# A change to a kernel

A Trainium2 kernel in Tile for eight cores. Each change is traced through the code before it is run; then its result is given, and at the end why.

## The inputs

From the reference program:

~~~python
kernel_name = 'mk_flamingo_gated_d1_seqx_r2_3557a7'
~~~

The reference program's inputs, by name, type and shape, before any split over the cores:

~~~text
x: bfloat16 [16, 512, 512]
ctx_1024: bfloat16 [16, 512, 512]
g_xattn: bfloat16 [1]
g_ffn: bfloat16 [1]
L0_xattn_Wq: bfloat16 [512, 1024]
L0_xattn_Wk: bfloat16 [512, 1024]
L0_xattn_Wv: bfloat16 [512, 1024]
L0_xattn_Wo: bfloat16 [1024, 512]
L0_ffn_W_r: bfloat16 [512, 512]
L0_ffn_W_k: bfloat16 [512, 512]
L0_ffn_W_v: bfloat16 [512, 512]
L0_ffn_mu_r: bfloat16 [512]
L0_ffn_mu_k: bfloat16 [512]
~~~

## The kernel

This version passes the check below.

~~~python
from concourse import mybir
import concourse.bass as bass
from concourse.libnrt import PhysicalAddress, get_dma_mask_from_physical, logical_to_physical_core_id
F32 = mybir.dt.float32
BF = mybir.dt.bfloat16
I32 = mybir.dt.int32
AF = mybir.ActivationFunctionType
ALU = mybir.AluOpType
B = 2
S = 512
D = 512
H = 16
NP = 8
VW = 66
EPS = 1e-5
CLAMP = 60.0
SUM_LO, SUM_HI = 1e-18, 1e25
def input_shard_spec():
    ax = ("core_a", "core_b", "hbm")
    return {"x": (ax, None, None), "ctx_1024": (ax, None, None)}
def kernel(tc, ins, outs):
    nc = tc.nc
    out = outs[0]
    x_d, c_d = ins["x"], ins["ctx_1024"]
    groups = [list(range(8))]
    with (
        tc.sbuf_pool(name="const", bufs=1) as cst,
        tc.sbuf_pool(name="work", bufs=2) as wk,
        tc.sbuf_pool(name="recv", bufs=1) as rp,
        tc.psum_pool(name="ps_s", bufs=2) as ps_s,
        tc.psum_pool(name="ps_m", bufs=2) as ps_m,
        tc.psum_pool(name="ps_o", bufs=1) as ps_o,
        tc.psum_pool(name="ps_t", bufs=1) as ps_t,
    ):
        x_sb = [cst.tile([128, 4, D], BF, name=f"x{b}") for b in range(B)]
        c_sb = [wk.tile([128, 4, D], BF, name="raw", bufs=3) for b in range(B)]
        wq = cst.tile([128, 4, 1024], BF, name="wq")
        wk_ = cst.tile([128, 4, 1024], BF, name="wk_")
        wv = cst.tile([128, 4, 1024], BF, name="wv")
        wo = cst.tile([128, 8, D], BF, name="wo")
        wfrT = cst.tile([128, 4, 4, 128], BF, name="wfrT")
        wfkT = cst.tile([128, 4, 4, 128], BF, name="wfkT")
        wfvT = cst.tile([128, 4, 4, 128], BF, name="wfvT")
        def load_act(dst, src, b, lo=0, hi=4):
            nc.sync.dma_start(out=dst[:, lo:hi, :],
                              in_=src[b].rearrange("(t p) d -> p t d", p=128)[:, lo:hi, :])
        def load_w(dst, name, lo=None, hi=None):
            src = ins[name].rearrange("(c p) n -> p c n", p=128)
            if lo is None:
                nc.sync.dma_start(out=dst[:], in_=src)
            else:
                nc.sync.dma_start(out=dst[:, :, lo:hi], in_=src[:, :, lo:hi])
        load_act(c_sb[0], c_d, 0, 0, 2)
        load_act(c_sb[0], c_d, 0, 2, 4)
        load_w(wk_, "L0_xattn_Wk", 0, 256)
        load_act(x_sb[0], x_d, 0)
        load_w(wk_, "L0_xattn_Wk", 256, 512)
        load_w(wq, "L0_xattn_Wq", 0, 512)
        load_w(wv, "L0_xattn_Wv", 0, 512)
        load_w(wk_, "L0_xattn_Wk", 512, 1024)
        load_w(wq, "L0_xattn_Wq", 512, 1024)
        load_w(wv, "L0_xattn_Wv", 512, 1024)
        mu = cst.tile([128, 2, 4], BF, name="mu")
        g_raw = cst.tile([128, 2], BF, name="g_raw")
        wfk = wk.tile([128, 4, D], BF, name="raw", bufs=3)
        load_w(wfk, "L0_ffn_W_k")
        load_act(c_sb[1], c_d, 1)
        load_act(x_sb[1], x_d, 1)
        load_w(wo, "L0_xattn_Wo")
        nc.sync.dma_start(out=mu[:, 0, :], in_=ins["L0_ffn_mu_r"].rearrange("(c p) -> p c", p=128))
        nc.sync.dma_start(out=mu[:, 1, :], in_=ins["L0_ffn_mu_k"].rearrange("(c p) -> p c", p=128))
        nc.sync.dma_start(out=g_raw[:, 0:1], in_=ins["g_xattn"][:].partition_broadcast(128))
        nc.sync.dma_start(out=g_raw[:, 1:2], in_=ins["g_ffn"][:].partition_broadcast(128))
        wfr = wk.tile([128, 4, D], BF, name="raw", bufs=3)
        load_w(wfr, "L0_ffn_W_r")
        wfv = wk.tile([128, 4, D], BF, name="raw", bufs=3)
        load_w(wfv, "L0_ffn_W_v")
        ident = cst.tile([128, 128], BF, name="ident")
        nc.gpsimd.memset(ident[:], 1.0)
        nc.gpsimd.affine_select(ident[:], ident[:], [[-1, 128]], ALU.is_equal, 0.0,
                                base=0, channel_multiplier=1)
        power = cst.tile([128, 4], F32, name="power")
        nc.gpsimd.memset(power[:], -0.5)
        vaug = [cst.tile([128, 4, H, VW], BF, name=f"vaug{b}") for b in range(B)]
        nc.gpsimd.memset(vaug[0][:, :, :, 64:66], 1.0)
        band = cst.tile([128, 2, 384], BF, name="band")
        nc.gpsimd.memset(band[:], 8.0 * CLAMP)
        for lo, sgn in ((0, -1), (256, 1)):
            blk = band[:, :, lo:lo + 128]
            nc.gpsimd.affine_select(blk, blk, [[0, 2], [sgn, 128]], ALU.is_ge, -16384.0,
                                    base=0, channel_multiplier=-sgn)
        nc.gpsimd.memset(vaug[1][:, :, :, 64:66], 1.0)
        every = [rp.tile([128, 7, D], BF, name=f"every{i}") for i in range(3)]
        every += [rp.tile([128, 7, D // 2], BF, name=f"half{i}") for i in range(2)]
        for e in every:
            nc.gpsimd.memset(e[:].rearrange("p r d -> p (r d)").bitcast(F32), 0.0)
        ones = cst.tile([128, 128], BF, name="ones")
        nc.gpsimd.memset(ones[:], 1.0)
        flags = cst.tile([128, 8, 4], F32, name="flags")
        flag = cst.tile([128, 1], I32, name="flag")
        mub = cst.tile([128, 2, 4, 128], BF, name="mub")
        gt = cst.tile([128, 2], F32, name="gt")
        mu32 = cst.tile([128, 4], F32, name="mu32")
        rcs = cst.tile([128, 32, 4], F32, name="rcs")
        def small_consts():
            nc.scalar.activation(gt[:], g_raw[:], AF.Tanh)
            nc.gpsimd.tensor_scalar(gt[:, 1:2], gt[:, 1:2], 0.5, None, ALU.mult)
            for p in range(3, NP):
                nc.gpsimd.tensor_scalar(wo[:, p, :], wo[:, p, :], gt[:, 0:1], None, ALU.mult)
            nc.gpsimd.tensor_copy(mu32[:], mu[:, 0, :])
            nc.gpsimd.tensor_copy(mub[:], mu[:].unsqueeze(3).to_broadcast([128, 2, 4, 128]))
        def gate_ops():
            for p in range(3):
                yield nc.vector.tensor_scalar(wo[:, p, :], wo[:, p, :], gt[:, 0:1], None, ALU.mult)
        def rstd_ops(var, n, res):
            h = wk.tile([128, n], F32, name=f"nv{n}", bufs=3)
            y = wk.tile([128, n], F32, name=f"ny{n}", bufs=4)
            res.append(y)
            nc.gpsimd.tensor_scalar(h[:], var, EPS, None, ALU.add)
            yield nc.gpsimd.tensor_tensor(y[:], h[:], power[:, 0:n], ALU.pow)
        def transpose_block(dst, src, on_act=False, wide=False):
            if wide:
                pt = ps_m.tile([128, 512], F32, name="pm")[:].bitcast(BF)
            else:
                pt = ps_t.tile([128, 512], BF, name="pt")
            for c in range(4):
                nc.tensor.transpose(pt[:, c * 128:(c + 1) * 128], src[:, c * 128:(c + 1) * 128], ident[:])
            res = pt[:, 0:512].rearrange("p (c t) -> p c t", c=4)
            if on_act:
                nc.scalar.activation(dst, res, AF.Copy)
            else:
                nc.vector.tensor_copy(dst, res)
        def stats(mv, src):
            st = wk.tile([128, 6], F32, name="st")
            nc.vector.bn_stats(st[:], src)
            nc.vector.bn_aggr(mv, st[:])
        cT = [None] * B
        xnT = [None] * B
        def flip_many(dst, srcs, pt, act, scale=None):
            for k, src in enumerate(srcs):
                for c in range(4):
                    o = k * 512 + c * 128
                    nc.tensor.transpose(pt[:, o:o + 128], src[:, c * 128:(c + 1) * 128], ident[:])
            n = len(srcs)
            res = pt.rearrange("p (t c q) -> p t c q", t=n, c=4)
            if act:
                nc.scalar.activation(dst[:, 0:act], res[:, 0:act], AF.Copy, scale=1.0 if scale is None else scale)
            if act < n:
                nc.vector.tensor_copy(dst[:, act:n], res[:, act:n])
        def flip_pair(dst, srcs, act, scale=None):
            pt = ps_m.tile([128, 512], F32, name="pm")[:].bitcast(BF)
            flip_many(dst, srcs, pt, act, scale)
        def prep_c(b, t):
            if cT[b] is None:
                cT[b] = wk.tile([128, 4, 4, 128], BF, name="cT")
            flip_pair(cT[b][:, t:t + 2], [c_sb[b][:, t + k, :] for k in range(2)], 2)
        mv4 = {}
        def prep_x_ops(b, t, g=2):
            mv = wk.tile([128, g, 2], F32, name=f"mv{g}", bufs=2)
            sts = []
            for k in range(g):
                st = wk.tile([128, 6], F32, name="st", bufs=4)
                yield nc.vector.bn_stats(st[:], x_sb[b][:, t + k, :])
                sts.append(st)
            for k in range(g):
                yield nc.vector.bn_aggr(mv[:, k, :], sts[k][:])
            res = []
            for k in range(0, g, 2):
                mvs[b, t + k] = (mv[:, k:k + 2, :], res, k)
            yield from rstd_ops(mv[:, :, 1], g, res)
        mvs = {}
        def norm_x_ops(b, t):
            mv, (rs,), o = mvs[b, t]
            xn = wk.tile([128, 2, D], BF, name="xn2")
            mvs[b, t] = xn
            for k in range(2):
                yield nc.vector.tensor_scalar(xn[:, k, :], x_sb[b][:, t + k, :], mv[:, k, 0:1], rs[:, o + k:o + k + 1],
                                              ALU.subtract, ALU.mult)
        def prep_x(b, t, act=1):
            if xnT[b] is None:
                xnT[b] = wk.tile([128, 4, 4, 128], BF, name="xnT")
            xn = mvs.pop((b, t))
            flip_pair(xnT[b][:, t:t + 2], [xn[:, k, :] for k in range(2)], act)
        def transpose_weight(raw, dst, t, scale=None, act=2):
            flip_pair(dst[:, t:t + 2], [raw[:, t + k, :] for k in range(2)], act, scale)
        def proj_v(b, t, n):
            pm = ps_m.tile([128, 512], F32, name="pm")
            for c in range(4):
                nc.tensor.matmul(pm[:], lhsT=cT[b][:, t, c, :],
                                 rhs=wv[:, c, n * 512:(n + 1) * 512], start=c == 0, stop=c == 3)
            nc.scalar.activation(vaug[b][:, t, n * 8:(n + 1) * 8, 0:64],
                                 pm[:].rearrange("p (h d) -> p h d", h=8), AF.Copy)
        kT, qT = {}, {}
        def proj(dst, nm, w, src, b, p):
            pm = ps_m.tile([128, 512], F32, name="pm")
            for c in range(4):
                nc.tensor.matmul(pm[:].rearrange("p (t q) -> p t q", t=4), lhsT=w[:, c, p * 128:(p + 1) * 128],
                                 rhs=src[b][:, :, c, :],
                                 start=c == 0, stop=c == 3)
            t = wk.tile([128, S], BF, name=nm, bufs=12)
            nc.scalar.activation(t[:], pm[:], AF.Copy)
            dst[b, p] = t
        def proj_k(b, p):
            proj(kT, "kT", wk_, cT, b, p)
        def proj_q(b, p):
            proj(qT, "qT", wq, xnT, b, p)
        def kblocks(i):
            return [j for j in (i - 1, i, i + 1) if 0 <= j < 4]
        def scores(b, i, p):
            js = kblocks(i)
            w = 128 * len(js)
            k, q = kT[b, p], qT[b, p]
            sp = ps_s.tile([128, 2, 512], F32, name="sp")
            for n, j in enumerate(js):
                for h in range(2):
                    nc.tensor.matmul(sp[:, h, n * 128:(n + 1) * 128],
                                     lhsT=k[64 * h:64 * h + 64, j * 128:(j + 1) * 128],
                                     rhs=q[64 * h:64 * h + 64, i * 128:(i + 1) * 128], start=True, stop=True)
            return sp
        def clamp(b, i, p, sp):
            w = 128 * len(kblocks(i))
            sc = wk.tile([128, 2, 384], F32, name="sc", bufs=3)
            off = 128 if i == 0 else 0
            nc.vector.scalar_tensor_tensor(sc[:, :, 0:w], sp[:, :, 0:w], -8.0 * CLAMP,
                                           band[:, :, off:off + w], ALU.max, ALU.min)
            return sc
        def expo(b, i, p, sc):
            w = 128 * len(kblocks(i))
            PT = wk.tile([128, 2, 384], BF, name="PT", bufs=4)
            nc.scalar.activation(PT[:, :, 0:w], sc[:, :, 0:w], AF.Exp, scale=0.125)
            return PT
        ons, pos, ots = {}, {}, {}
        def attend(b, i, p, PT):
            js = kblocks(i)
            r = b * 4 + i
            if p == 0:
                ons[r] = wk.tile([128, 1024], BF, name="on", bufs=2)
            if p % 2 == 0:
                pos[r] = ps_o.tile([128, 4, 65], F32, name="po")
            po = pos[r]
            for h in range(2):
                for n, j in enumerate(js):
                    nc.tensor.matmul(po[:, 2 * (p % 2) + h, :], lhsT=PT[:, h, n * 128:(n + 1) * 128],
                                     rhs=vaug[b][:, j, 2 * p + h, 0:65],
                                     start=n == 0, stop=n == len(js) - 1)
        def recip(b, i, p):
            r = b * 4 + i
            nc.vector.reciprocal(rcs[:, r * 4 + p // 2, :].unsqueeze(2), pos[r][:, :, 64:65])
        def scale(b, i, p):
            r = b * 4 + i
            g = p // 2
            rc = rcs[:, r * 4 + g, :].unsqueeze(2)
            nc.vector.tensor_tensor(ons[r][:, g * 256:(g + 1) * 256].rearrange("p (h d) -> p h d", h=4),
                                    pos[r][:, :, 0:64], rc.to_broadcast([128, 4, 64]), ALU.mult)
        def flip_on(r, half):
            if half == 0:
                ots[r] = wk.tile([128, 8, 128], BF, name="ot", bufs=2)
            transpose_block(ots[r][:, 4 * half:4 * half + 4, :], ons[r][:, 512 * half:512 * half + 512], on_act=True)
        x1s = {}
        x2T = {}
        mixed, kss, sgs = {}, {}, {}
        def out_proj(b, t, part=(0, 8)):
            r = b * 4 + t
            if part[0] == 0:
                pms[r] = ps_m.tile([128, 512], F32, name="pm")
            for p in range(*part):
                nc.tensor.matmul(pms[r][:], lhsT=ots[r][:, p, :], rhs=wo[:, p, :],
                                 start=p == 0, stop=p == NP - 1)
        pms, xns = {}, {}
        def norm2_ops(b, t):
            r = b * 4 + t
            x1 = wk.tile([128, D], F32, name="x1", bufs=3)
            x1s[r] = x1
            yield nc.vector.tensor_tensor(x1[:], pms.pop(r)[:], x_sb[b][:, t, :], ALU.add)
            st = wk.tile([128, 6], F32, name="st", bufs=4)
            yield nc.vector.bn_stats(st[:], x1[:])
            mv = wk.tile([128, 2], F32, name="mv1", bufs=4)
            yield nc.vector.bn_aggr(mv[:], st[:])
            res = []
            yield from rstd_ops(mv[:, 1:2], 1, res)
            xn = wk.tile([128, D], BF, name="xn", bufs=2)
            xns[r] = xn
            yield nc.vector.tensor_scalar(xn[:], x1[:], mv[:, 0:1], res[0][:], ALU.subtract, ALU.mult)
        def turn(b, t):
            r = b * 4 + t
            x2 = wk.tile([128, 4, 130], BF, name="x2T", bufs=2)
            if t == 0:
                nc.gpsimd.memset(x2[:, :, 0:2], 0.0)
            else:
                nc.vector.tensor_copy(x2[:, :, 0:2], x2T[r - 1][:, :, 128:130])
            transpose_block(x2[:, :, 2:130], xns.pop(r)[:], on_act=True, wide=r >= 4)
            x2T[r] = x2
        def mix_ops(b, t):
            r = b * 4 + t
            cur = x2T[r][:, :, 2:130]
            prv = x2T[r][:, :, 1:129]
            df = wk.tile([128, 4, 128], BF, name="df", bufs=2)
            yield nc.vector.tensor_tensor(df[:], cur, prv, ALU.subtract)
            xr = wk.tile([128, 4, 128], BF, name="xr", bufs=2)
            xk = wk.tile([128, 4, 128], BF, name="xk", bufs=2)
            if r >= 5:
                yield nc.vector.tensor_tensor(xk[:], df[:], mub[:, 1], ALU.mult)
                yield nc.vector.tensor_tensor(xk[:], xk[:], prv, ALU.add)
            else:
                nc.gpsimd.tensor_tensor(xk[:], df[:], mub[:, 1], ALU.mult)
                nc.gpsimd.tensor_tensor(xk[:], xk[:], prv, ALU.add)
            nc.gpsimd.tensor_tensor(xr[:], df[:], mub[:, 0], ALU.mult)
            nc.gpsimd.tensor_tensor(xr[:], xr[:], prv, ALU.add)
            mixed[r] = (xr, xk)
        def ffn_k(b, t):
            xr, xk = mixed[b * 4 + t]
            pk = ps_m.tile([128, 512], F32, name="pm")
            for n in range(4):
                for c in range(4):
                    nc.tensor.matmul(pk[:, n * 128:(n + 1) * 128], lhsT=wfkT[:, n, c, :],
                                     rhs=xk[:, c, :], start=c == 0, stop=c == 3)
            ks = wk.tile([128, 512], BF, name="ks")
            ka = wk.tile([128, 512], F32, name="ka", bufs=1)
            nc.scalar.activation(ka[:], pk[:], AF.Relu)
            nc.scalar.activation(ks[:], ka[:], AF.Square)
            kss[b * 4 + t] = ks
        def ffn_r(b, t):
            xr, xk = mixed[b * 4 + t]
            pr = ps_m.tile([128, 512], F32, name="pm")
            for c in range(4):
                nc.tensor.matmul(pr[:].rearrange("p (t q) -> p t q", t=4), lhsT=xr[:, c, :], rhs=wfrT[:, :, c, :],
                                 start=c == 0, stop=c == 3)
            sg = wk.tile([128, D], F32, name="sg")
            nc.scalar.activation(sg[:], pr[:], AF.Tanh, scale=0.5)
            sgs[b * 4 + t] = sg
        def ffn_v(b, t):
            ks = kss.pop(b * 4 + t)
            pv = ps_m.tile([128, 512], F32, name="pm")
            for c in range(4):
                nc.tensor.matmul(pv[:].rearrange("p (t q) -> p t q", t=4), lhsT=ks[:, c * 128:(c + 1) * 128],
                                 rhs=wfvT[:, :, c, :], start=c == 0, stop=c == 3)
            pms[b * 4 + t] = pv
        def finish_ops(b, t):
            sg, pv = sgs.pop(b * 4 + t), pms.pop(b * 4 + t)
            x1 = x1s[b * 4 + t]
            if t < 3:
                yield nc.vector.scalar_tensor_tensor(sg[:], sg[:], 1.0, pv[:], ALU.add, ALU.mult)
                y = wk.tile([128, D], BF, name="y")
                ys[b * 4 + t] = y
                yield nc.gpsimd.tensor_tensor(y[:], sg[:], x1[:], ALU.add)
                return
            y = wk.tile([128, D], BF, name="y")
            ys[b * 4 + t] = y
            eng = nc.vector if b else nc.gpsimd
            for h in range(2):
                cols = slice(h * 256, h * 256 + 256)
                yield nc.vector.scalar_tensor_tensor(sg[:, cols], sg[:, cols], 1.0, pv[:, cols], ALU.add, ALU.mult)
                yield eng.tensor_tensor(y[:, cols], sg[:, cols], x1[:, cols], ALU.add)
        ys = {}
        outv = out.rearrange("(r b) s d -> b s r d", r=8)
        def gather(cc, b, t, y):
            rows = slice(t * 128, (t + 1) * 128)
            parts = [(t, 0, D)] if t < 3 else [(3, 0, 256), (4, 256, 512)]
            if t == 3:
                nc.scalar.dma_start(out=outv[b, rows, 0, :], in_=y[:])
            for arm in tc.SwitchCoreId([mybir.EngineType.Pool, mybir.EngineType.SP], n=256):
                first = arm.logical - arm.logical % 8
                phys = [logical_to_physical_core_id(first + r, arm.node_id_4, trn_type="TRN2") for r in range(8)]
                masks = [get_dma_mask_from_physical(p, phys[0]) for p in phys]
                r = arm.logical % 8
                if r:
                    to = PhysicalAddress.from_phys(phys[0])
                    for n, lo, hi in parts:
                        cc.remote_dma(every[n][:, r - 1, :], y[:, lo:hi], remote_sem=cc.sems[n], pid=to.pnc,
                                      routing_id=to.rid, dma_engine_mask=masks[r])
                else:
                    if t == 0:
                        cc.wait_entry_barrier(synchronizes=[e[:] for e in every])
                    inc = sum(bin(m).count("1") for m in masks[1:])
                    for n, lo, hi in parts:
                        cc.wait_inc(cc.sems[n], inc, acquire=[every[n][:]])
                    if t < 3:
                        nc.sync.dma_start(out=outv[b, rows, 0, :], in_=y[:])
                    for n, lo, hi in parts:
                        nc.sync.dma_start(out=outv[b, rows, 1:8, lo:hi], in_=every[n][:])
        mine = cst.tile([128, 4], F32, name="mine")
        def check_sums():
            ext = wk.tile([128, 2], F32, name="ext", bufs=1)
            sums = rcs[:].rearrange("p a b -> p (a b)")
            yield nc.vector.tensor_reduce(ext[:, 0:1], sums, mybir.AxisListType.X, ALU.max)
            yield nc.vector.tensor_reduce(ext[:, 1:2], sums, mybir.AxisListType.X, ALU.min)
            yield nc.vector.tensor_scalar(ext[:, 0:1], ext[:, 0:1], 1.0 / SUM_LO, None, ALU.is_gt)
            yield nc.vector.scalar_tensor_tensor(mine[:], ext[:, 1:2].to_broadcast([128, 4]), 1.0 / SUM_HI,
                                           ext[:, 0:1].to_broadcast([128, 4]), ALU.is_lt, ALU.add)
        def share_flag(cc):
            cc.remote_dma_broadcast_einops(flags[:], mine[:], remote_sem=cc.sems[5], repeat="R p f -> S p R f")
        def gathers():
            for b in range(B):
                yield
                shared = [e[:] for e in every] + ([flags[:]] if b else [])
                with tc.collective(replica_groups=groups, shared_outs=shared, sems=5 + b,
                                   stream=f"post{b}") as cc:
                    for t in range(4):
                        if t:
                            yield
                        if b and t == 1:
                            share_flag(cc)
                        gather(cc, b, t, ys.pop(b * 4 + t))
                        if b and t == 3:
                            cc.wait_inc(cc.sems[5], 16, acquire=[flags[:]])
            yield
        gath = gathers()
        next(gath)
        NU = 64
        units = [(r // 4, r % 4, p) for r in range(8) for p in range(NP)]
        Z, M, ends = {}, {}, set()
        def put(where, n, *fs):
            where.setdefault(n, []).extend(fs)
        def micro(n, gen, plan):
            for k, count in enumerate(plan):
                put(M, n + k, *[lambda: next(gen, None)] * count)
        def warm(k):
            pt = ps_t.tile([128, 512], BF, name="pt")
            for _ in range(k):
                nc.tensor.transpose(pt[:, 0:128], ident[:], ident[:])
        last = {}
        def flip_half(dst, src, pt, act):
            for c in range(2):
                nc.tensor.transpose(pt[:, c * 128:(c + 1) * 128], src[:, c * 128:(c + 1) * 128], ident[:])
            res = pt[:, 0:256].rearrange("p (c t) -> p c t", c=2)
            if act:
                nc.scalar.activation(dst, res, AF.Copy)
            else:
                nc.vector.tensor_copy(dst, res)
        def last_out(lo, hi):
            for p in range(lo, hi):
                nc.tensor.matmul(x1s[7], lhsT=ots[7][:, p, :], rhs=wo[:, p, :], start=False, stop=p == NP - 1)
        def last_rounds():
            u, v = units[62:64]
            turn(1, 2)
            x1 = x1s[7] = ps_s.tile([128, 2, 512], F32, name="sp")[:, 0, :]
            spare = ps_s.tile([128, 2, 512], F32, name="sp")
            turned = spare[:, 0, :].bitcast(BF)
            ots[7] = wk.tile([128, 8, 128], BF, name="ot", bufs=2)
            flip_many(ots[7][:, 0:4, :].unsqueeze(1), [ons[7][:, 0:512]], spare[:, 1, 0:256].bitcast(BF), 1)
            nc.tensor.matmul(x1, lhsT=ident[:], rhs=x_sb[1][:, 3, :], start=True, stop=False)
            attend(*u, PTs.pop(u))
            attend(*v, PTs.pop(v))
            flip_half(ots[7][:, 4:6, :], ons[7][:, 512:768], ps_t.tile([128, 512], BF, name="pt"), True)
            mix6 = mix_ops(1, 2)
            next(mix6)
            recip(*v)
            scale(*v)
            next(mix6)
            last_out(0, 2)
            flip_half(ots[7][:, 6:8, :], ons[7][:, 768:1024], turned, False)
            last_out(2, 8)
            for _ in mix6:
                pass
            for _ in finish_ops(1, 1):
                pass
            ffn_k(1, 2)
            ffn_r(1, 2)
            x2 = wk.tile([128, 4, 130], BF, name="x2T", bufs=2)
            nc.vector.tensor_copy(x2[:, :, 0:2], x2T[6][:, :, 128:130])
            for _ in check_sums():
                pass
            st = wk.tile([128, 6], F32, name="st", bufs=4)
            nc.vector.bn_stats(st[:], x1)
            mv = wk.tile([128, 2], F32, name="mv1", bufs=4)
            nc.vector.bn_aggr(mv[:], st[:])
            res = []
            for _ in rstd_ops(mv[:, 1:2], 1, res):
                pass
            next(gath)
            xn = wk.tile([128, D], BF, name="xn", bufs=2)
            for h in range(2):
                cols = slice(h * 256, h * 256 + 256)
                nc.vector.tensor_scalar(xn[:, cols], x1[:, cols], mv[:, 0:1], res[0][:], ALU.subtract, ALU.mult)
            for h in range(2):
                flip_half(x2[:, 2 * h:2 * h + 2, 2:130], xn[:, h * 256:h * 256 + 256],
                          turned if h else ps_t.tile([128, 512], BF, name="pt"), False)
            ffn_v(1, 2)
            df = wk.tile([128, 4, 128], BF, name="df", bufs=2)
            xr = wk.tile([128, 4, 128], BF, name="xr", bufs=2)
            xk = wk.tile([128, 4, 128], BF, name="xk", bufs=2)
            halves = [slice(0, 2), slice(2, 4)]
            prvs = [x2[:, cs, 1:129] for cs in halves]
            for cs, prv in zip(halves, prvs):
                nc.vector.tensor_tensor(df[:, cs], x2[:, cs, 2:130], prv, ALU.subtract)
            for cs in halves:
                nc.vector.tensor_tensor(xk[:, cs], df[:, cs], mub[:, 1, cs], ALU.mult)
            for cs, prv in zip(halves, prvs):
                nc.vector.tensor_tensor(xk[:, cs], xk[:, cs], prv, ALU.add)
            for c in range(4):
                nc.scalar.activation(xr[:, c], df[:, c], AF.Copy, scale=mu32[:, c:c + 1])
            sg, x1b = sgs.pop(6), x1s[6]
            y = ys[6] = wk.tile([128, D], BF, name="y")
            nc.vector.scalar_tensor_tensor(sg[:], sg[:], 1.0, pms.pop(6)[:], ALU.add, ALU.mult)
            nc.gpsimd.tensor_tensor(y[:, 0:256], sg[:, 0:256], x1b[:, 0:256], ALU.add)
            nc.vector.tensor_tensor(xr[:], xr[:], x2[:, :, 1:129], ALU.add)
            nc.vector.tensor_tensor(y[:, 256:512], sg[:, 256:512], x1b[:, 256:512], ALU.add)
            next(gath)
            ks = wk.tile([128, 512], BF, name="ks")
            ka = wk.tile([128, 512], F32, name="ka", bufs=1)
            for h, pk in enumerate((ps_m.tile([128, 512], F32, name="pm"), spare[:, 1, :])):
                cols = slice(h * 256, h * 256 + 256)
                for n in range(2):
                    for c in range(4):
                        nc.tensor.matmul(pk[:, n * 128:(n + 1) * 128], lhsT=wfkT[:, 2 * h + n, c, :],
                                         rhs=xk[:, c, :], start=c == 0, stop=c == 3)
                nc.scalar.activation(ka[:, cols], pk[:, 0:256], AF.Relu)
            for h in range(2):
                cols = slice(h * 256, h * 256 + 256)
                nc.vector.tensor_tensor(ks[:, cols], ka[:, cols], ka[:, cols], ALU.mult)
            sg = wk.tile([128, D], F32, name="sg")
            parts = [slice(0, 256), slice(256, 512)]
            for h, cols in enumerate(parts):
                pr = ps_m.tile([128, 512], F32, name="pm")[:, 0:256]
                for c in range(4):
                    nc.tensor.matmul(pr.rearrange("p (t q) -> p t q", t=2), lhsT=xr[:, c, :],
                                     rhs=wfrT[:, 2 * h:2 * h + 2, c, :], start=c == 0, stop=c == 3)
                nc.scalar.activation(sg[:, cols], pr, AF.Tanh, scale=0.5)
            y = ys[7] = wk.tile([128, D], BF, name="y")
            pvs = [ps_m.tile([128, 512], F32, name="pm")[:, 0:256], spare[:, 0, 0:256]]
            for h, pv in enumerate(pvs):
                for c in range(4):
                    nc.tensor.matmul(pv.rearrange("p (t q) -> p t q", t=2), lhsT=ks[:, c * 128:(c + 1) * 128],
                                     rhs=wfvT[:, 2 * h:2 * h + 2, c, :], start=c == 0, stop=c == 3)
            for cols, pv in zip(parts, pvs):
                nc.vector.scalar_tensor_tensor(sg[:, cols], sg[:, cols], 1.0, pv, ALU.add, ALU.mult)
                nc.vector.tensor_tensor(y[:, cols], sg[:, cols], x1[:, cols], ALU.add)
            next(gath)
        L = lambda f, *a: (lambda: f(*a))
        K, Q, V = (lambda b, p: L(proj_k, b, p)), (lambda b, p: L(proj_q, b, p)), (lambda b, t, h: L(proj_v, b, t, h))
        W = lambda raw, dst, t, act=2: L(transpose_weight, raw, dst, t, gt[:, 1:2] if raw is wfv else None, act)
        plan = {
            0: (Q(0, 2), Q(0, 3), K(0, 4), Q(0, 4)),
            1: (K(0, 5), Q(0, 5), V(0, 0, 1)),
            2: (K(0, 6), Q(0, 6), K(0, 7), Q(0, 7)),
            3: (V(0, 1, 1), V(0, 2, 0), L(prep_c, 1, 0), L(prep_c, 1, 2), small_consts),
            4: (V(0, 2, 1), L(prep_x, 1, 0, 0), L(prep_x, 1, 2, 2), W(wfk, wfkT, 0)),
            5: (W(wfk, wfkT, 2, 0), K(1, 0)),
            6: (V(0, 3, 0), W(wfr, wfrT, 0, 0)),
            7: (V(0, 3, 1), W(wfr, wfrT, 2, 0), K(1, 1)),
            8: (W(wfv, wfvT, 0), Q(1, 0), Q(1, 1), W(wfv, wfvT, 2)),
            9: (K(1, 2), Q(1, 2)),
            10: (K(1, 3), Q(1, 3)),
            12: (K(1, 4), Q(1, 4)),
            13: (K(1, 5), Q(1, 5), V(1, 0, 0)),
            14: (V(1, 1, 0),),
            15: (K(1, 6),),
            16: (Q(1, 6), K(1, 7)),
            17: (Q(1, 7), V(1, 0, 1)),
            18: (V(1, 1, 1),),
            19: (V(1, 2, 0),),
            20: (V(1, 2, 1),),
            23: (V(1, 3, 0),),
            24: (V(1, 3, 1),),
        }
        for d, work in plan.items():
            put(Z, d, *work)
        micro(1, prep_x_ops(1, 0), (12,))
        micro(2, norm_x_ops(1, 0), (2,))
        micro(2, prep_x_ops(1, 2), (12,))
        micro(3, norm_x_ops(1, 2), (2,))
        micro(5, gate_ops(), (3,))
        for r in range(8):
            b, t = r // 4, r % 4
            n = 4 * r
            if r < 7:
                Z.setdefault(n + 3, []).insert(1, L(flip_on, r, 0))
            if r < 7:
                if r >= 5:
                    n -= 1
                put(Z, n + 5, L(flip_on, r, 1))
                put(Z, n + 6, L(out_proj, b, t))
                micro(n + 7, norm2_ops(b, t), (3, 2))
            if r < 6:
                Z.setdefault(n + 9, []).insert(0, L(turn, b, t))
                micro(n + 10, mix_ops(b, t), (4,))
                if r == 5:
                    put(Z, n + 11, lambda: None, L(ffn_k, b, t))
                    put(Z, n + 12, L(ffn_r, b, t), L(ffn_v, b, t))
                else:
                    Z.setdefault(n + 11, []).extend([L(ffn_k, b, t), L(ffn_r, b, t)])
                    put(Z, n + 12, L(ffn_v, b, t))
            if r < 5:
                micro(n + 13, finish_ops(b, t), (4 if t == 3 else 2,))
                ends.add(n + 13)
        E = mybir.EngineType
        with tc.manual_schedule(engines={E.PE, E.Activation, E.DVE, E.Pool}):
            warm(24)
            cT[0] = wk.tile([128, 4, 4, 128], BF, name="cT")
            for t in (0, 2):
                pt = ps_s.tile([128, 2, 512], F32, name="sp")[:, 0, :].bitcast(BF)
                flip_many(cT[0][:, t:t + 2], [c_sb[0][:, t + k, :] for k in range(2)], pt, 2 - t)
            for _ in prep_x_ops(0, 0, 4):
                pass
            for t in (0, 2):
                for _ in norm_x_ops(0, t):
                    pass
            for p in range(4):
                proj_k(0, p)
            proj_v(0, 0, 0)
            proj_v(0, 1, 0)
            prep_x(0, 0, 2)
            prep_x(0, 2, 0)
            proj_q(0, 0)
            proj_q(0, 1)
            PTs, ahead, late = {}, [], []
            for d in range(32):
                now = units[2 * d:2 * d + 2]
                prev = units[2 * d - 2:2 * d] if d else []
                sps = [ahead.pop() if ahead else scores(*now[0]), scores(*now[1])]
                todo = list(Z.get(d, ()))
                small = list(M.get(d, ()))
                def one():
                    if small:
                        small.pop(0)()
                scs = []
                for u, sp in zip(now, sps):
                    scs.append(clamp(*u, sp))
                    while late:
                        late.pop(0)()
                    one()
                if now:
                    PTs[now[0]] = expo(*now[0], scs[0])
                if todo:
                    todo.pop(0)()
                for u in prev:
                    attend(*u, PTs.pop(u))
                if prev:
                    recip(*prev[1])
                    one()
                    scale(*prev[1])
                while small and d < 20:
                    one()
                if now:
                    PTs[now[1]] = expo(*now[1], scs[1])
                for f in [lambda: None] + todo:
                    f()
                    if 19 < d < 31 and not ahead and units[2 * d + 2][0::2] in qT:
                        ahead.append(scores(*units[2 * d + 2]))
                late = small
                if d in ends or d == 31:
                    for f in late:
                        f()
                    late = []
                if d in ends:
                    next(gath)
            last_rounds()
        bad = wk.tile([128, 1], BF, name="bad", bufs=1)
        nc.vector.tensor_reduce(bad[:], flags[:], mybir.AxisListType.XY, ALU.max)
        cnt = ps_s.tile([128, 2, 512], F32, name="sp")
        nc.tensor.matmul(cnt[:, 0, 0:1], lhsT=ones[:], rhs=bad[:], start=True, stop=True)
        nc.vector.tensor_copy(flag[:], cnt[:, 0, 0:1])
        again = nc.values_load(flag[0:1, 0:1], min_val=0, max_val=256)
        def true_max_scores(b, i, p):
            js = kblocks(i)
            w = 128 * len(js)
            k, q = kT[b, p], qT[b, p]
            sp = ps_s.tile([128, 2, 512], F32, name="sp")
            for h in range(2):
                nc.tensor.matmul(sp[:, h, 0:w], lhsT=q[64 * h:64 * h + 64, i * 128:(i + 1) * 128],
                                 rhs=k[64 * h:64 * h + 64, js[0] * 128:js[0] * 128 + w], start=True, stop=True)
            sc = wk.tile([128, 2, 384], F32, name="sc", bufs=3)
            nc.vector.tensor_copy(sc[:, :, 0:w], sp[:, :, 0:w])
            for j, sgn in ((i - 1, 1), (i + 1, -1)):
                if 0 <= j < 4:
                    lo = 0 if j < i else w - 128
                    blk = sc[:, :, lo:lo + 128]
                    nc.gpsimd.affine_select(blk, blk, [[0, 2], [sgn, 128]], ALU.is_ge, -3e38,
                                            base=0, channel_multiplier=-sgn)
            mx = wk.tile([128, 2], F32, name="mx", bufs=1)
            nc.vector.tensor_reduce(mx[:], sc[:, :, 0:w], mybir.AxisListType.X, ALU.max)
            nc.vector.tensor_scalar(mx[:], mx[:], -0.125, None, ALU.mult)
            P = wk.tile([128, 2, 384], BF, name="PT", bufs=4)
            PT = wk.tile([128, 2, 384], BF, name="PT", bufs=4)
            for h in range(2):
                nc.scalar.activation(P[:, h, 0:w], sc[:, h, 0:w], AF.Exp, bias=mx[:, h:h + 1], scale=0.125)
                pt = ps_t.tile([128, 512], BF, name="pt")
                for n in range(len(js)):
                    nc.tensor.transpose(pt[:, n * 128:(n + 1) * 128], P[:, h, n * 128:(n + 1) * 128], ident[:])
                nc.vector.tensor_copy(PT[:, h, 0:w], pt[:, 0:w])
            return PT
        def drain(ops):
            for _ in ops:
                pass
        def all_again():
            for b in range(B):
                cT[b] = xnT[b] = None
                raw = wk.tile([128, 4, D], BF, name="raw", bufs=3)
                load_act(raw, c_d, b)
                c_sb[b] = raw
                for t in (0, 2):
                    prep_c(b, t)
                    drain(prep_x_ops(b, t))
                    drain(norm_x_ops(b, t))
                    prep_x(b, t)
                for p in range(NP):
                    proj_k(b, p)
                    proj_q(b, p)
                for t in range(4):
                    r = b * 4 + t
                    for p in range(NP):
                        attend(b, t, p, true_max_scores(b, t, p))
                        if p % 2:
                            recip(b, t, p)
                            scale(b, t, p)
                    flip_on(r, 0)
                    flip_on(r, 1)
                    out_proj(b, t)
                    drain(norm2_ops(b, t))
                    turn(b, t)
                    drain(mix_ops(b, t))
                    ffn_k(b, t)
                    ffn_r(b, t)
                    ffn_v(b, t)
                    drain(finish_ops(b, t))
                    y = ys.pop(r)
                    rows = slice(t * 128, (t + 1) * 128)
                    for half in range(2):
                        cols = slice(half * 256, half * 256 + 256)
                        part = wk.tile([128, 4, 128], BF, name="df", bufs=2)[:, 0:2, :].rearrange("p a b -> p (a b)")
                        nc.vector.tensor_copy(part, y[:, cols])
                        wide = wk.tile([128, 4, D], BF, name="raw", bufs=3)
                        got = wide[:].rearrange("p a d -> p (a d)").rearrange("p (r d) -> p r d", r=8)
                        with tc.collective(replica_groups=groups, shared_outs=[got], sems=1) as cc:
                            cc.remote_dma_broadcast_einops(got, part, remote_sem=cc.sems[0],
                                                           repeat="R p f -> S p R f")
                            cc.wait_inc(cc.sems[0], 16, acquire=[got])
                        nc.sync.dma_start(out=outv[b, rows, :, cols], in_=got)
        with tc.If(again > 0):
            all_again()
~~~

## The check

Each version is built for the chip and then run in the instruction-level simulator with its race detector on. The run must end, and the outputs must be finite and agree with the reference within bounds. A version can fail by a data race, a semaphore race, a deadlock, NaN or inf, wrong values, a read of memory that it has not written, or a refusal by the build. The simulator fills memory that was never written with NaN and refuses most reads of bytes that still belong to an earlier tile. Tile gives a tile its slot at its first write; tiles of one tag take their slots in the order in which the code first writes them, while other ready work may be reordered; a deadlock over slots is found when the kernel is built.

## Change 1, to the kernel above

~~~diff
--- before.py
+++ after.py
@@ -627,9 +627,10 @@
                     attend(*u, PTs.pop(u))
                 if prev:
                     recip(*prev[1])
-                    one()
+                    if d < 20:
+                        one()
                     scale(*prev[1])
-                while small and d < 20:
+                while small and d < 13:
                     one()
                 if now:
                     PTs[now[1]] = expo(*now[1], scs[1])
@@ -638,10 +639,8 @@
                     if 19 < d < 31 and not ahead and units[2 * d + 2][0::2] in qT:
                         ahead.append(scores(*units[2 * d + 2]))
                 late = small
-                if d in ends or d == 31:
-                    for f in late:
-                        f()
-                    late = []
+                while late and (d == 31 or d == 25 or (d in ends and (d - 13) // 4 not in ys)):
+                    late.pop(0)()
                 if d in ends:
                     next(gath)
             last_rounds()
~~~

### Trace

1. Hunks in order.
   - Hunk 1a: `if d < 20: one()` between `recip` and `scale`; from d=20 one micro-op fewer runs there.
   - Hunk 1b: `while small and d < 13` replaces `d < 20`; leftovers for d=13..19 go to `late`.
   - Hunk 2: the flush after the todos runs at d=31, at d=25, or at an end d while `(d - 13) // 4` is not in `ys`; otherwise `late` survives to the next trip.
   - Only issue places move. Tags concerned: pm, x1, st, mv1, df, xk, xr, sg, y. No shape, index or semaphore is edited.

2. Contents of M. Norm2 (3,2) sits at 7/8, 11/12, 15/16, 19/20, 23/24, then r=5 at 26/27 and r=6 at 30/31, since `n -= 1` holds for r>=5. Mix (4) sits at 10, 14, 18, 22, 26 and 29. Finish sits at 13, 17, 21, 25 and 29, with four calls at 25. `ends` is {13,17,21,25,29}.

3. Trips 0..12 are unaltered. For 13..19, each trip has two `one()` after clamps and one after `recip`, three in all. Counts are 2,4,3,2,2,4,3. Only trips 14 and 18 leave one call. For r<5, `mix_ops` yields once after `df`; the second `next` issues all Pool work and sets `mixed[r]`. The leftover is a `next(gen, None)` on an exhausted generator, so nothing real moves.

4. Trips 20..24, two calls each. At 23, norm2 of r=4 issues the x1 add and bn_stats; bn_aggr goes to `late`. At 24 `while late: late.pop(0)()` runs it after the first clamp, before that trip's `one()` issues `rstd`, and the second clamp is followed by xn. `turn(1,0)` is in Z[25] and pops `xns[4]` afterwards. Generator order is kept.

5. Trip 25: could the gather read half a y? Finish of r=3 issues stt and add for columns 0:256 at the clamps. The other stt and add are left in `late`. `ys[3]` is already set, because the t==3 branch stores it before any half is computed; the membership test alone would skip the flush. The `d == 25` term flushes both before `next(gath)`, which closes it.

6. Trip 25, tag pm with two slots: does the later second stt hang `out_proj(1,1)`? The stt reads pv, written by `ffn_v(0,3)` in Z[24]. Z[25] takes pm for `turn(1,0)` (wide), then for `out_proj(1,1)`. The turn tile can use the slot not held by pv, and its reader, the ACT copy, is issued at once. Even if out_proj had to wait for pv's slot, the second stt needs only pv and sg. DVE work ahead of it is clamp, recip and scale, whose scores and attends precede out_proj on PE. The add consuming out_proj comes at trip 27. No cycle.

7. Trips 13, 17, 21 and 29: can `ys.pop` miss? With t<3 the second call sets `ys[r]` and issues the y add before its yield; both calls fall at the two clamps. Keys are 0, 1, 2 and 4, matching `(d - 13) // 4`.

8. Trip 26: M is mix4 (4), then norm2 of r=5 (3). Two calls finish mix4; `late` holds two empty calls and the norm2 three. They run at 27 after the first clamp, exactly where the x1 add already ran. `ffn_k(1,0)` in Z[27] finds `mixed[4]`.

9. Trip 29: M is finish4 (2), then mix5 (4). Finish runs at the clamps; key 4 is in `ys`, so all four mix5 calls survive past the gather. Does `ffn_k(1,1)` find `mixed[5]`? It is in Z[30], after a `lambda: None`. The first clamp of trip 30 drains `late`; the fourth call sets `mixed[5]`. Pool now issues xr behind the gather's Pool part. On core 0 the gather waits for other cores' y(4), and their sends precede their own mix5, so nothing there depends on core 0's xr. That is delay only.

10. Trips 30 and 31: norm2 of r=6 issues x1 and bn_stats, with bn_aggr at 31 after the first clamp, then rstd and xn at the two clamps. `d == 31` empties any rest. `last_rounds` calls `turn(1, 2)`, whose `xns.pop(6)` is filled. `mixed[5]` also precedes `ffn_r` in Z[31].

11. Aliasing: `late = small` shares one list, but `small` is rebuilt each trip and popping mutates only that list. No call is lost or doubled. The recip/scale pair loses only an unrelated neighbour on DVE; Tile places waits by dependency.

12. Weighing: the riskiest accesses are the second half of y(3), closed by `d == 25`, and `mixed[5]`, closed by the `late` drain at trip 30. First-write order of the moved tags is kept. No fault was found; the forecast is a pass.

Verdict before the run: it passes the check (chance of passing: 92 in 100).

### Result

The version passed the check.

## Why change 1 passed

A near version read memory that it had not written, or went out of bounds:

~~~text
concourse.bass_interp.WorkerFailure: Worker process crashed during simulation: 2 (exit code 1), 3 (exit code 1), 4 (exit code 1), 5 (exit code 1), 6 (exit code 1), 7 (exit code 1), 8 (exit code 1)
Worker 2 raised RuntimeError: Attempt to read data for sbuf tensor y_2963 (id: 271) accessed memory that's potentially conflicting with
- y_1829 (line 343, id: 207)
(The other workers' errors are in this exception's `raised`, and on stderr.)
~~~

From that version to this one:

~~~diff
--- before.py
+++ after.py
@@ -640,5 +640,5 @@
                         ahead.append(scores(*units[2 * d + 2]))
                 late = small
-                while late and (d == 31 or (d in ends and (d - 13) // 4 not in ys)):
+                while late and (d == 31 or d == 25 or (d in ends and (d - 13) // 4 not in ys)):
                     late.pop(0)()
                 if d in ends:
~~~

The place most easily broken is trip 25. With the `one()` after `recip` now under `if d < 20:`, the four finish calls of row 3 meet only two `one()` slots there, after the clamps; the `while small` loop did not run at trip 25 before the change either. Those two issue the first `scalar_tensor_tensor` and the add for columns 0:256, so the calls that fill columns 256:512 sit in `late`. `finish_ops` does `ys[b * 4 + t] = y` before any half is computed when t is 3, so `(d - 13) // 4 not in ys` is already false. Only `d == 25` runs the two calls before `next(gath)`, whose gather sends `y[:, lo:hi]` for `(3, 0, 256), (4, 256, 512)`.

The near version lacks exactly that term. Its gather therefore reads the second half of a y tile that nothing has yet written there. The message fits: reading `y_2963` met bytes still belonging to the earlier `y_1829`, likely the previous user of that slot among the two of tag y. The rule, a refused read of bytes that belong to an earlier tile, comes from the statement of the check and the message.

For t below 3, `ys` is set by the second call, which also issues the only add, so the membership test is sound there.

On a chip. No chip run of this version is shown, and a pass in the simulator leaves that open.

The trace in hindsight. The forecast was right. Step 5 decided it: it saw that `ys[3]` is stored early, that "the membership test alone would skip the flush", and that `d == 25` closes it; the near run confirms this.

Step 6 names the right users of pm: `ffn_v(0,3)` is in Z[24], and for r=5, with n=19, the second `flip_on` falls at n+5, which is Z[24], and `out_proj(1,1)` at n+6, which is Z[25], behind `turn(1,0)`.



The pass settles the doubt in step 6 over pm slots and those in steps 8 and 9 over `mixed[4]` and `mixed[5]`, for the checker only.

To carry over. When a change delays generator-issued writes and flushes them only while a key is not yet present, check whether the key is stored before the last write; if so, find the line that flushes before the reader.
